# A change to a kernel

A Trainium2 kernel in raw Bass. Each change is traced through the code before it is run; then its result is given, and at the end why.

## The inputs

From the reference program:

~~~python
kernel_name = 'mk_seq_postln_d1_jaxref_r8_bf76f9'
_drawn_inputs = setup_inputs
def setup_inputs(seed: int=0):
    np.random.seed(seed)
    _w = jnp.asarray
    def _L0_attn_setup():
        import jax, jax.numpy as jnp
        import numpy as np
        DIM = 128
        HEADS = 16
        HEAD_DIM = DIM // HEADS
        FEAT = 32
        B, N = (4, 512)
        def _elu1(x):
            return jnp.where(x > 0, x + 1.0, jnp.exp(x))
        key = jax.random.key(seed)
        k_x, k_qkv, k_proj, k_wo, k_bo = jax.random.split(key, 5)
        x = jax.random.normal(k_x, (B, N, DIM), dtype=jnp.float32)
        w_qkv = jax.random.normal(k_qkv, (DIM, 3 * DIM), dtype=jnp.float32) * (1.0 / np.sqrt(DIM))
        proj_matrix = jax.random.normal(k_proj, (HEADS, HEAD_DIM, FEAT), dtype=jnp.float32) * (1.0 / np.sqrt(HEAD_DIM))
        w_out = jax.random.normal(k_wo, (DIM, DIM), dtype=jnp.float32) * (1.0 / np.sqrt(DIM))
        b_out = jax.random.normal(k_bo, (DIM,), dtype=jnp.float32) * 0.01
        return {'x': x, 'w_qkv': w_qkv, 'proj_matrix': proj_matrix, 'w_out': w_out, 'b_out': b_out}
    _L0_attn_in = _L0_attn_setup()
    def _L0_ffn_setup():
        import jax, jax.numpy as jnp
        import numpy as np
        EPS = 1e-12
        def _l2norm(v):
            n = jnp.sqrt(jnp.sum(v * v, axis=-1, keepdims=True))
            return v / jnp.maximum(n, EPS)
        key = jax.random.key(seed)
        ks = jax.random.split(key, 6)
        B, S, D, F, E = (2, 256, 128, 512, 8)
        std = 0.02
        return {'x': jax.random.normal(ks[0], (B, S, D), jnp.float32), 'Wp': jax.random.normal(ks[1], (D, D), jnp.float32) * (1.0 / np.sqrt(D)), 'sim_matrix': jax.random.normal(ks[2], (E, D), jnp.float32) * std, 'temperature': jnp.asarray(1.0, jnp.float32), 'W1': jax.random.normal(ks[3], (E, D, F), jnp.float32) * (1.0 / np.sqrt(D)), 'b1': jnp.zeros((E, F), jnp.float32), 'W2': jax.random.normal(ks[4], (E, F, D), jnp.float32) * (1.0 / np.sqrt(F)), 'b2': jnp.zeros((E, D), jnp.float32)}
    _L0_ffn_in = _L0_ffn_setup()
    _d = {'L0_attn_x': _L0_attn_in['x'], 'L0_attn_w_qkv': _L0_attn_in['w_qkv'], 'L0_attn_proj_matrix': _L0_attn_in['proj_matrix'], 'L0_attn_w_out': _L0_attn_in['w_out'], 'L0_attn_b_out': _L0_attn_in['b_out'], 'L0_ffn_Wp': _L0_ffn_in['Wp'], 'L0_ffn_sim_matrix': _L0_ffn_in['sim_matrix'], 'L0_ffn_temperature': _L0_ffn_in['temperature'], 'L0_ffn_W1': _L0_ffn_in['W1'], 'L0_ffn_b1': _L0_ffn_in['b1'], 'L0_ffn_W2': _L0_ffn_in['W2'], 'L0_ffn_b2': _L0_ffn_in['b2']}
    _x0 = _d['L0_attn_x']
    _d['L0_attn_x'] = jax.random.normal(jax.random.fold_in(jax.random.key(seed), 1), (8, 512, 128), dtype=_x0.dtype)
    del _x0
    return _d
def setup_inputs(seed=0):
    import zlib
    import numpy as np
    out = dict(_drawn_inputs(seed))
    spreads = {'L0_ffn_b1': (0.0, 0.1), 'L0_ffn_b2': (0.0, 0.1)}
    factors = {}
    for name, (base, spread) in spreads.items():
        noise = np.random.default_rng([zlib.crc32(name.encode()), seed]).standard_normal(out[name].shape)
        drawn = base * np.exp(spread * noise) if base else spread * noise
        out[name] = jnp.asarray(drawn.astype(out[name].dtype))
    for name, factor in factors.items():
        out[name] = (out[name] * factor).astype(out[name].dtype)
    return out
~~~

## The kernel

This version passes the check below. Parts that the changes do not touch are left out, as marked.

~~~python
from contextlib import ExitStack
import concourse.bass as bass
from concourse import mybir
F32 = mybir.dt.float32
F32R = mybir.dt.float32r
BF16 = mybir.dt.bfloat16
U32 = mybir.dt.uint32
I32 = mybir.dt.int32
ALU = mybir.AluOpType
ACT = mybir.ActivationFunctionType
AX = mybir.AxisListType
def build_layer(nc, x, w_qkv, proj_matrix, w_out, b_out, wp, sim, temperature, w1, b1, w2, b2, out, comb_dram):
    SEQS, N, D = x.shape
    HEADS, HD, FEAT = proj_matrix.shape
    E, _, F = w1.shape
    P = 128
    T = N // P
    NF = HEADS * FEAT
    FC = NF // P
    HC = HEADS // FC
    G = P // FC
    CH = F // P
    GW = D + E
    TOP = 8
    LN_EPS, DEN_EPS, NORM_EPS = 1e-5, 1e-8, 1e-12
    assert D == P and N == 512 and NF == 512 and F == 512
    XW = D + 4
    PAIRS = 2 * SEQS * N
    CAP = SEQS * N + P
    NT = PAIRS // P + E - 1
    EARLY = 4
    N1 = -(-(2 * N * EARLY - E * (P - 1)) // P)
    N2 = NT - N1
    SEGS = SEQS * E
    BIG = 1.0e9
    MAGIC = 12582912.0
    HALF_UP = 127.0 / 128 - 63.5 / 128
    HALF_DOWN = -63.5 / 128
    CW = F + CH
    BW = CW + D
    XR = 16
    YR = 12
    LOOK = 4
    WR = 3
    ZR = 4
    def last_tile(s):
        return min(2 * N // P * (max(s, EARLY - 1) + 1) + E - 1, NT - 1)
    PE_TAIL = {0: "sums7", 1: "gate6_num7", 2: "expand7", 3: "mix7", 4: "rank6", 7: "x2T7", 9: "gate7", 12: "rank7"}
    ACT_TAIL = {0: "sums7_gate6", 1: "num7", 6: "tanh6", 8: "x2T7", 9: "squares7", 13: "tanh7"}
    DVE_TAIL = {1: "guard6_invert7", 2: "attn7", 3: "top6_stats7", 6: "rows7", 7: "place6", 9: "weigh6", 10: "guard7",
                11: "top7", 12: "place7", 14: "list_a", 15: "weigh7", 16: "list_b", 17: "list_c", 18: "list_d"}
    PADS_AT = 12
    Y_EARLY = 8
    C_AT = {0: 47, 1: 51, 2: 55, 3: 59, 4: 63, 5: 67, 6: 71}
    C_AGGR, C_SHIFT, C_ROWS, C_STORE = 6, 9, 10, 13
    with ExitStack() as ctx:
        def sb(name, shape, dt=F32):
            return ctx.enter_context(nc.sbuf_tensor(name, shape, dt))
        def sem(name):
            return ctx.enter_context(nc.semaphore(name))
        xs_dram = nc.dram_tensor("routed_rows", (E * CAP, XW), F32, kind="Internal").ap()
        y_dram = nc.dram_tensor("expert_rows", (PAIRS, D), F32, kind="Internal").ap()
# ... lines 63 to 70 left out
        center = sb("center", [P, D])
# ... lines 72 to 77 left out
        wqkv_raw = sb("wqkv_raw", [P, 3 * D])
# ... lines 79 to 95 left out
        sim_s = sb("sim_s", [E, 4])
        inv_temp = sb("inv_temp", [E, 1])
        simT = sb("simT", [P, E])
        gate_w = sb("gate_w", [P, GW])
        w2_sb = sb("w2_sb", [P, E * F])
        b1_rows = sb("b1_rows", [E * CH, P])
        w1_sb = sb("w1_sb", [P, E, BW])
        w1_flat = w1_sb[:, :, :].rearrange("p e f -> p (e f)")
        x_tok = sb("x_tok", [P, 2, T, D])
        xT = sb("xT", [P, 2, N])
        xT_hi, xT_lo = sb("xT_hi", [P, 2, N], F32R), sb("xT_lo", [P, 2, N], F32R)
        v_tok = sb("v_tok", [P, T * D])
        expo = sb("expo", [P, 2, 2 * NF])
        relu = sb("relu", [P, 2, 2 * NF])
        k_feat = sb("k_feat", [P, T, NF])
        q_feat = sb("q_feat", [P, FC, N])
        kv_m = sb("kv_m", [P, 2, P])
        kv_w = sb("kv_w", [P, P])
        ks_w = sb("ks_w", [P, FC * (G + HC)])
# ... lines 115 to 171 left out
        pair = [ctx.enter_context(nc.psum_tensor(f"pair{i}", [P, 2, N], F32)) for i in range(2)]
        B = [pair[0][:, 0, :], pair[0][:, 1, :], pair[1][:, 0, :], pair[1][:, 1, :]]
        B += [ctx.enter_context(nc.psum_tensor(f"bank{i}", [P, N], F32))[:, :] for i in range(4, 8)]
# ... lines 175 to 178 left out
        s_dest = sem("s_dest")
        s_ones = sem("s_ones")
        s_proj_bd = sem("s_proj_bd")
        s_wqkT_ps, s_wqkT = sem("s_wqkT_ps"), sem("s_wqkT")
        s_fold, s_fold_hi, s_fold_lo = sem("s_fold"), sem("s_fold_hi"), sem("s_fold_lo")
        s_sim, s_sim_root = sem("s_sim"), sem("s_sim_root")
        s_cols_ps, s_cols, s_b1_cols = sem("s_cols_ps"), sem("s_cols"), sem("s_b1_cols")
        s_gfold, s_gw = sem("s_gfold"), sem("s_gw")
        s_x_in = [sem("s_x_in0"), sem("s_x_in1")]
        s_xT, s_xT_sb, s_xT_hi, s_xT_lo = sem("s_xT"), sem("s_xT_sb"), sem("s_xT_hi"), sem("s_xT_lo")
        s_v, s_v_tok = sem("s_v"), sem("s_v_tok")
        s_pre, s_relu, s_feat = sem("s_pre"), sem("s_relu"), sem("s_feat")
        s_kv, s_kv_m, s_kv_T, s_kv_w = sem("s_kv"), sem("s_kv_m"), sem("s_kv_T"), sem("s_kv_w")
        s_num, s_num_sb, s_den, s_den_sb, s_inv = (
            sem("s_num"), sem("s_num_sb"), sem("s_den"), sem("s_den_sb"), sem("s_inv"))
        s_spread, s_attnT = sem("s_spread"), sem("s_attnT")
        s_mask4, s_wo_c, s_bo, s_bo3 = sem("s_mask4"), sem("s_wo_c"), sem("s_bo"), sem("s_bo3")
        s_mix, s_ln1, s_rs1, s_x2 = sem("s_mix"), sem("s_ln1"), sem("s_rs1"), sem("s_x2")
        s_x2T, s_x2T_sb = sem("s_x2T"), sem("s_x2T_sb")
        s_gate, s_sq, s_nc, s_in_norm = sem("s_gate"), sem("s_sq"), sem("s_nc"), sem("s_in_norm")
        s_scores, s_best, s_gap, s_tanh = sem("s_scores"), sem("s_best"), sem("s_gap"), sem("s_tanh")
# ... lines 200 to 215 left out
        x_view = x.rearrange("s (p t) d -> s p t d", t=T)
        out_view = out.rearrange("s (p t) d -> s p t d", t=T)
        y_view = y_dram.rearrange("(s p t k) d -> s p t k d", p=P, t=T, k=2)
        def cols(t):
            return slice(t * P, (t + 1) * P)
        def x2T_bank(s):
            return B[4] if s < SEQS - 1 else B[5]
        def gate_banks(s):
            return (B[4], B[5]) if s < SEQS - 1 else (B[6], B[7])
        def rank_bank(s):
            return B[7] if s < SEQS - 1 else B[5]
        def wait_if(eng, semaphore, value):
            if value > 0:
                eng.wait_ge(semaphore, value)
        def listed(i):
            return (tab1, i) if i < N1 else (tab2, i - N1)
        def wait_listed(eng, i):
            if i == 0:
                eng.wait_ge(s_tab1, 1)
            if i == N1:
                eng.wait_ge(s_tab2, 1)
        block = ctx.enter_context(nc.Block())
        @block.sync
        def _(sp):
            def load_x(s):
                wait_if(sp, s_xT, s - 1)
                sp.dma_start(x_tok[:, s % 2, :, :], x_view[s]).then_inc(s_x_in[s % 2], 16)
            def load_tile(i):
                wait_listed(sp, i)
                if i == 0:
                    sp.wait_ge(s_sc0, 64 * EARLY)
                    sp.wait_ge(s_sc1, 64 * EARLY)
                if i == N1:
                    sp.wait_ge(s_sc0, 64 * SEQS)
                    sp.wait_ge(s_sc1, 64 * SEQS)
                    sp.wait_ge(s_pads, 16 * E)
                if i >= XR:
                    sp.wait_ge(s_ysc[(i - XR) % YR], 16 * ((i - XR) // YR + 1))
                tab, j = listed(i)
                row = sp.value_load(tab[j:j + 1, 2:3], min_val=0, max_val=E * CAP - P)
                sp.dma_start(xt[:, i % XR, :], xs_dram[bass.ds(row, P), :]).then_inc(s_xt[i % XR], 16)
            def write_pad(e):
                if e == 0:
                    sp.wait_ge(s_pad_row, 1)
                row = sp.value_load(pad_row[0:1, e:e + 1], min_val=0, max_val=E * CAP - P)
                sp.dma_start(xs_dram[bass.ds(row, P), :], pad_rows[:, :]).then_inc(s_pads, 16)
            def load_y(s):
                for r in range(YR):
                    sp.wait_ge(s_ysc[r], 16 * ((last_tile(s) - r) // YR + 1))
                wait_if(sp, s_z, T * (s - 1))
                sp.dma_start(yb[:, s % 2, :, :, :], y_view[s]).then_inc(s_yb[s % 2], 16)
            def load_last(t):
                s = SEQS - 1
                if t == 0:
                    for r in range(YR):
                        sp.wait_ge(s_ysc[r], 16 * ((NT - 1 - r) // YR + 1))
                    sp.wait_ge(s_z, T * (s - 1))
                sp.dma_start(yb[:, s % 2, t, :, :], y_view[s, :, t, :, :]).then_inc(s_yb_last[t], 16)
            def store_last(i):
                s = SEQS - 1
                sp.wait_ge(s_norm, 2 * s + i + 1)
                sp.dma_start(out_view[s, :, 2 * i:2 * i + 2, :], z[:, s % ZR, 2 * i:2 * i + 2, :])\
                    .then_inc(s_out[s % ZR], 16)
            def store(s):
                sp.wait_ge(s_norm, 2 * s + 2)
                sp.dma_start(out_view[s], z[:, s % ZR, :, :]).then_inc(s_out[s % ZR], 16)
            sp.dma_start(wqkv_raw[:, :], w_qkv).then_inc(s_in_qkv, 16)
            sp.dma_start(proj_raw[:, :], proj_matrix.rearrange("h i f -> (h i) f")).then_inc(s_in_qkv, 16)
            load_x(0)
# ... lines 285 to 291 left out
            sp.dma_start(w1_sb[:, :, 0:F], w1.rearrange("e d f -> d e f")).then_inc(s_in_w1, 16)
            sp.dma_start(w2_sb[:, :].rearrange("p (e c d) -> p e c d", e=E, c=CH),
                         w2.rearrange("e (c p) d -> p e c d", p=P)).then_inc(s_in_w2, 16)
            sp.dma_start(w1_sb[:, :, CW:BW], b2.partition_broadcast(P)).then_inc(s_in_bias, 16)
            for s in range(2, SEQS):
                load_x(s)
            for i in range(LOOK):
                load_tile(i)
            for i in range(NT + 14):
                if 0 <= i - PADS_AT < E:
                    write_pad(i - PADS_AT)
                if i + LOOK < NT:
                    load_tile(i + LOOK)
                for s in range(SEQS - 1):
                    if i == C_AT[s] - 3:
                        load_y(s)
                    if i == C_AT[s] + C_STORE:
                        store(s)
                if i == NT + 4:
                    for t in range(T):
# ... lines 312 to 318 left out
            def root_ln1(s):
                pool.wait_ge(s_ln1, 3 * s + 3)
                nc.gpsimd.tensor_tensor(rs1[:, :], ve1[:, :], minus_half[:, :], ALU.pow).then_inc(s_rs1, 1)
            def root_norm(s):
                pool.wait_ge(s_nc, s + 1)
                nc.gpsimd.tensor_tensor(inv_norm[:, :], norm_c[:, :], minus_half[:, :], ALU.pow).then_inc(s_in_norm, 1)
            def root_ln2(s):
                pool.wait_ge(s_ln2, 2 * s + 2)
                nc.gpsimd.tensor_tensor(rs2[:, s % 2, :], ve2[:, s % 2, :], minus_half[:, :], ALU.pow).then_inc(s_rs2, 1)
            def root_last(i):
                s = SEQS - 1
                ts = slice(2 * i, 2 * i + 2)
                pool.wait_ge(s_ln2, 2 * s + 2 * i + 2)
                nc.gpsimd.tensor_tensor(rs2[:, s % 2, ts], ve2[:, s % 2, ts], minus_half[:, ts], ALU.pow)\
                    .then_inc(s_rs2, 1)
            def scatter_rows(s, k, semaphore, ts):
                for t in ts:
                    pool.indirect_dma_start(
                        out=xs_dram, out_offset=bass.IndirectOffsetOnAxis(ap=slot_of[:, s, t, k:k + 1], axis=0),
                        in_=x2[:, s * T + t, :], in_offset=None, bounds_check=E * CAP - 1, oob_is_err=False)\
                        .then_inc(semaphore, 16)
            def first_choice(s, ts):
                if 0 in ts:
                    pool.wait_ge(s_x2, s + 1)
                    pool.wait_ge(s_slots, s + 1)
                    wait_if(pool, s_sc0, 64 * s)
                scatter_rows(s, 0, s_sc0, ts)
            def second_choice(s, ts):
                if 0 in ts:
                    pool.wait_ge(s_sc0, 64 * (s + 1))
                    nc.gpsimd.iota(x2_i[:, s * T:(s + 1) * T, D], [[2, T]], base=2 * N * s + 1,
                                   channel_multiplier=2 * T).then_inc(s_bump, 1)
                    pool.wait_ge(s_bump, s + 1)
                    wait_if(pool, s_sc1, 64 * s)
                scatter_rows(s, 1, s_sc1, ts)
            def scatter_y(i):
                pool.wait_ge(s_y, i + 1)
                pool.indirect_dma_start(
                    out=y_dram, out_offset=bass.IndirectOffsetOnAxis(ap=xt_u[:, i % XR, D:D + 1], axis=0),
                    in_=y_sb[:, i % YR, :], in_offset=None, bounds_check=PAIRS - 1, oob_is_err=False)\
                    .then_inc(s_ysc[i % YR], 16)
# ... lines 360 to 441 left out
            root_last(0)
            root_last(1)
        @block.tensor
        def _(pe):
            def three(dst, w_hi, w_lo, m_hi, m_lo, start=True, stop=True):
                nc.tensor.matmul(dst, w_hi, m_hi, start=start, stop=False)
                nc.tensor.matmul(dst, w_hi, m_lo, start=False, stop=False)
                return nc.tensor.matmul(dst, w_lo, m_hi, start=False, stop=stop)
            def transpose_x(s):
                pe.wait_ge(s_x_in[s % 2], 16 * (s // 2) + 16)
                wait_if(pe, s_scores, s - 2)
                for t in range(T):
                    mm = nc.tensor.transpose(B[4][:, cols(t)], x_tok[:, s % 2, t, :], ident[:, :])
                mm.then_inc(s_xT, 1)
            def values(s):
                pe.wait_ge(s_xT_sb, s + 1)
                for t in range(T):
                    mm = nc.tensor.matmul(B[4][:, cols(t)], xT[:, s % 2, cols(t)], wqkv_raw[:, 2 * D:3 * D],
                                          start=True, stop=True)
                mm.then_inc(s_v, 1)
            def keys(s, i, j):
                if i == 0 and j == 0:
                    pe.wait_ge(s_xT_lo, s + 1)
                if j == 0:
                    wait_if(pe, s_relu, 4 * (s - 1) + 3 + i)
                t = cols(2 * i + j)
                mm = three(pair[1 - i][:, j, :], xT_hi[:, s % 2, t], xT_lo[:, s % 2, t], wk_hi[:, :], wk_lo[:, :])
                if j == 1:
                    mm.then_inc(s_pre, 1)
            def queries(s, i, j):
                if j == 0:
                    pe.wait_ge(s_relu, 4 * s + i + 1)
                c = cols(2 * i + j)
                mm = three(pair[1 - i][:, j, :], wq_hi[:, c], wq_lo[:, c], xT_hi[:, s % 2, :], xT_lo[:, s % 2, :])
                if j == 1:
                    mm.then_inc(s_pre, 1)
            def sums(s):
                pe.wait_ge(s_feat, 4 * s + 2)
                pe.wait_ge(s_v_tok, s + 1)
                wait_if(pe, s_scores, s - 1)
                if s == 0:
                    pe.wait_ge(s_ones, 4)
                for w in range(2):
                    for t in range(T):
                        for c in range(FC):
                            at = t * D + c * G
                            rows = v_tok[:, at:at + G] if w == 0 else ones_g[:, :]
                            mm = nc.tensor.matmul(B[5][c * G:(c + 1) * G, w * P:(w + 1) * P], rows, k_feat[:, t, cols(c)],
                                                  start=(t == 0), stop=(t == T - 1))
                mm.then_inc(s_kv, 1)
            def transpose_sums(s):
                pe.wait_ge(s_kv_m, s + 1)
                for w in range(2):
                    mm = nc.tensor.transpose(B[5][:, cols(w)], kv_m[:, w, :], ident[:, :])
                mm.then_inc(s_kv_T, 1)
            def numerators(s):
                pe.wait_ge(s_feat, 4 * s + 4)
                pe.wait_ge(s_kv_w, s + 1)
                wait_if(pe, s_x2, s)
                for c in range(FC):
                    mm = nc.tensor.matmul(B[6][c * G:(c + 1) * G, :], kv_w[:, c * G:(c + 1) * G], q_feat[:, c, :],
                                          start=True, stop=True)
                mm.then_inc(s_num, 1)
            def denominators(s):
                pe.wait_ge(s_feat, 4 * s + 4)
                pe.wait_ge(s_kv_w, s + 1)
                if s == 0:
                    pe.wait_ge(s_gw, 2)
                if s >= 2:
                    pe.wait_ge(s_pos, 4 * (s - 2) + 2)
                for c in range(FC):
                    for t in range(T):
                        mm = nc.tensor.matmul(B[7][t * G:(t + 1) * G, 0:P], ks_w[:, c * G:(c + 1) * G], q_feat[:, c, cols(t)],
                                              start=(c == 0), stop=(c == FC - 1))
                mm.then_inc(s_den, 1)
            def expand(s):
                pe.wait_ge(s_inv, s + 1)
                if s == 0:
                    pe.wait_ge(s_ones, 5)
                for t in range(T):
                    mm = nc.tensor.matmul(B[7][:, cols(t)], spread[:, t, :], inv_den[:, :], start=True, stop=True)
                mm.then_inc(s_spread, 1)
            def mix_x(s):
                pe.wait_ge(s_num_sb, s + 1)
                if s == 0:
                    pe.wait_ge(s_bo3, 1)
                    pe.wait_ge(s_ones, 6)
                nc.tensor.matmul(B[6], ones_b[0:3, :], bo3[:, :, :].rearrange("k t d -> k (t d)"), start=True, stop=False)
                for t in range(T):
                    nc.tensor.matmul(B[6][:, cols(t)], xT[:, s % 2, cols(t)], center[:, :], start=False, stop=False)
            def mix_heads(s):
                pe.wait_ge(s_attnT, s + 1)
                if s == 0:
                    pe.wait_ge(s_wo_c, 3)
                for t in range(T):
                    mm = nc.tensor.matmul(B[6][:, cols(t)], attnT[:, cols(t)], wo_c[:, :], start=False, stop=(t == T - 1))
                mm.then_inc(s_mix, 1)
            def transpose_x2(s):
                pe.wait_ge(s_x2, s + 1)
                if s < SEQS - 1:
                    pe.wait_ge(s_v_tok, min(s + 3, SEQS))
                else:
                    pe.wait_ge(s_scores, SEQS - 1)
                for t in range(T):
                    mm = nc.tensor.transpose(x2T_bank(s)[:, cols(t)], x2[:, s * T + t, 0:D], ident[:, :])
                mm.then_inc(s_x2T, 1)
            def gate(s):
                pe.wait_ge(s_x2T_sb, s + 1)
                if s < SEQS - 1:
                    pe.wait_ge(s_kv_w, s + 2)
                else:
                    pe.wait_ge(s_pos, 4 * (s - 1) + 2)
                for t in range(T):
                    at = t % 2 * GW
                    mm = nc.tensor.matmul(gate_banks(s)[t // 2][:, at:at + GW], x2T[:, cols(t)], gate_w[:, :],
                                          start=True, stop=True)
                mm.then_inc(s_gate, 1)
            def rank(s):
                pe.wait_ge(s_member, 3 * s + 3)
                pe.wait_ge(s_dest, 14)
                W = (T + 1) * E
                nc.tensor.matmul(rank_bank(s)[:, 0:W], tri[:, :], member[:, 1:T + 2, :].rearrange("p t e -> p (t e)"),
                                 start=True, stop=False)
                nc.tensor.matmul(rank_bank(s)[:, 0:W], ones_b[:, :],
                                 member[:, T + 2:2 * T + 3, :].rearrange("p t e -> p (t e)"),
                                 start=False, stop=True).then_inc(s_rank, 1)
            def keep_warm(n, bank):
                for _ in range(n):
                    nc.tensor.transpose(bank[:, 0:P], ident[:, :], ident[:, :])
# ... lines 571 to 573 left out
            for i in range(2):
                mm = nc.tensor.transpose(B[6][:, cols(i)], wqkv_raw[:, cols(i)], ident[:, :])
            mm.then_inc(s_wqkT_ps, 1)
            transpose_x(0)
            pe.wait_ge(s_wqkT, 1)
# ... lines 579 to 601 left out
            pe.wait_ge(s_cols, 1)
            nc.tensor.matmul(B[7][:, 0:E], wp_raw[:, :], simT[:, :], start=True, stop=True).then_inc(s_gfold, 1)
            sums(0)
            for s in range(1, SEQS):
# ... lines 606 to 616 left out
                denominators(r)
                numerators(r)
                for j in range(2):
                    queries(s, 0, j)
                expand(r)
                mix_x(r)
                for j in range(2):
                    queries(s, 1, j)
                mix_heads(r)
                if s + 1 < SEQS:
                    transpose_x(s + 1)
                if q >= 0:
                    rank(q)
                sums(s)
            def transpose_tile(i):
                pe.wait_ge(s_xt[i % XR], 16 * (i // XR) + 16)
                wait_if(pe, s_tT_sb, i)
                nc.tensor.transpose(B[2][:, 0:P], xt[:, i % XR, 0:D], ident[:, :]).then_inc(s_tT, 1)
            def up(i):
                pe.wait_ge(s_w1_t, i + 1)
                pe.wait_ge(s_tT_sb, i + 1)
                wait_if(pe, s_gelu, i - 1)
                for c in range(CH):
                    mm = nc.tensor.matmul(B[i % 2][:, cols(c)], w1_t[:, i % WR, cols(c)], xtT[:, i % 2, :],
                                          start=True, stop=True)
                mm.then_inc(s_up, 1)
            def down(i):
                wait_listed(pe, i)
# ... lines 645 to 650 left out
                if i == 1:
                    pe.wait_ge(s_scores, SEQS - 1)
                for c in range(CH):
                    rows = w2_sb[:, c * D:]
                    mm = nc.tensor.matmul(B[3 + i % 2][:, 0:D], h[:, i % 2, cols(c)], rows[:, bass.ds(offset, D)],
                                          start=(c == 0), stop=(c == CH - 1))
                mm.then_inc(s_down, 1)
            for i in range(NT + 2):
                at = PE_TAIL.get(i)
# ... lines 660 to 681 left out
                if 0 <= i - 1 < NT:
                    up(i - 1)
                if 0 <= i - 2 < NT:
                    down(i - 2)
        @block.scalar
        def _(act):
            def load_table(function):
                nc.scalar.activation(table_probe[:, :], minus_half[:, 0:1], function)
            def take_x(s):
                act.wait_ge(s_xT, s + 1)
                wait_if(act, s_pre, 4 * (s - 1))
                nc.scalar.activation(xT[:, s % 2, :], B[4], ACT.Copy).then_inc(s_xT_sb, 1)
                act.wait_ge(s_xT_sb, s + 1)
                nc.scalar.activation(xT_hi[:, s % 2, :], xT[:, s % 2, :], ACT.Copy).then_inc(s_xT_hi, 1)
            def exps(s, i):
                act.wait_ge(s_pre, 4 * s + i + 1)
                wait_if(act, s_feat, 4 * s + i - 1)
                src = pair[1 - i % 2][:, :, :].rearrange("p j n -> p (j n)")
                nc.scalar.activation(expo[:, i % 2, :], src, ACT.Exp)
                nc.scalar.activation(relu[:, i % 2, :], src, ACT.Relu).then_inc(s_relu, 1)
            def take_values(s):
                act.wait_ge(s_v, s + 1)
                nc.scalar.activation(v_tok[:, :], B[4], ACT.Copy).then_inc(s_v_tok, 1)
            def take_sums(s):
                act.wait_ge(s_kv_T, s + 1)
                if s == 0:
                    act.wait_ge(s_ones, 4)
                nc.scalar.activation(kv_w[:, :], B[5][:, 0:P], ACT.Copy)
                nc.scalar.activation(ks_w[:, :].rearrange("p (c w) -> p c w", c=FC)[:, :, 0:HC],
                                     B[5][:, P:2 * P].rearrange("p (c h i) -> p c h i", c=FC, i=HD)[:, :, :, 0], ACT.Copy)\
                    .then_inc(s_kv_w, 1)
            def take_numerators(s):
                act.wait_ge(s_num, s + 1)
                wait_if(act, s_attnT, s)
                nc.scalar.activation(num[:, :], B[6], ACT.Copy).then_inc(s_num_sb, 1)
            def take_x2(s):
                act.wait_ge(s_x2T, s + 1)
                wait_if(act, s_gate, s)
                nc.scalar.activation(x2T[:, :], x2T_bank(s), ACT.Copy).then_inc(s_x2T_sb, 1)
            def square_norms(s):
                act.wait_ge(s_gate, s + 1)
                wait_if(act, s_nc, s)
                for t in range(T):
                    at = t % 2 * GW
                    ins = nc.scalar.activation(squares[:, t, :], gate_banks(s)[t // 2][:, at:at + D], ACT.Square,
                                               accum_out=norm_sq[:, t:t + 1])
                ins.then_inc(s_sq, 1)
            def gap_to_tanh(s):
                act.wait_ge(s_gap, s + 1)
                nc.scalar.activation(gap_tanh[:, :], gap[:, :], ACT.Tanh, scale=0.5).then_inc(s_tanh, 1)
            act.wait_ge(s_const, 8)
            load_table(ACT.Exp)
            act.wait_ge(s_wqkT_ps, 1)
            nc.scalar.activation(wqkT[:, :, :].rearrange("p i d -> p (i d)"), B[6][:, 0:2 * P], ACT.Copy)\
                .then_inc(s_wqkT, 1)
            take_x(0)
            act.wait_ge(s_fold, 1)
            nc.scalar.activation(wk_hi[:, :], B[7], ACT.Copy).then_inc(s_fold_hi, 1)
            act.wait_ge(s_fold, 2)
            nc.scalar.activation(wq_hi[:, :], B[5], ACT.Copy).then_inc(s_fold_hi, 1)
            exps(0, 0)
            exps(0, 1)
            act.wait_ge(s_cols_ps, 1)
            nc.scalar.activation(simT[:, :], B[6][:, P:P + E], ACT.Copy).then_inc(s_cols, 1)
            nc.scalar.activation(w1_sb[:, :, F:CW], B[6][:, P + E:P + E + E * CH].rearrange("p (e c) -> p e c", e=E),
                                 ACT.Copy).then_inc(s_b1_cols, 1)
            nc.scalar.activation(gate_w[:, 0:D], B[6][:, 0:D], ACT.Copy).then_inc(s_gw, 1)
            exps(0, 2)
            take_x(1)
            exps(0, 3)
            act.wait_ge(s_gfold, 1)
            nc.scalar.activation(gate_w[:, D:GW], B[7][:, 0:E], ACT.Copy).then_inc(s_gw, 1)
            for s in range(1, SEQS):
                r, q = s - 1, s - 2
# ... lines 756 to 770 left out
            def gelu(i):
                act.wait_ge(s_up, i + 1)
                wait_if(act, s_down, i - 1)
                for c in range(CH):
                    ins = nc.scalar.activation(h[:, i % 2, cols(c)], B[i % 2][:, cols(c)], ACT.Gelu,
                                               bias=w1_t[:, i % WR, F + c:F + c + 1])
                ins.then_inc(s_gelu, 1)
            def last_rows(s, i):
                if i == 0:
                    act.wait_ge(s_nm2, s + 1)
                for t in (2 * i, 2 * i + 1):
                    ins = nc.scalar.activation(z[:, s % ZR, t, :], z[:, s % ZR, t, :], ACT.Identity,
                                               scale=rs2[:, s % 2, t:t + 1], bias=nm2[:, s % 2, t:t + 1])
                ins.then_inc(s_norm, 1)
# ... lines 785 to 802 left out
                    gelu(i - 1)
                for s in range(SEQS - 1):
                    if C_ROWS <= i - C_AT[s] < C_ROWS + 2:
                        last_rows(s, i - C_AT[s] - C_ROWS)
            for i in range(2):
                act.wait_ge(s_nm2, SEQS + i)
                last_rows(SEQS - 1, i)
        @block.vector
        def _(dve):
            def x_low(s):
                dve.wait_ge(s_xT_hi, s + 1)
                wait_if(dve, s_pre, 4 * (s - 1))
                nc.vector.tensor_tensor(xT_lo[:, s % 2, :], xT[:, s % 2, :], xT_hi[:, s % 2, :].bitcast(F32),
                                        ALU.subtract).then_inc(s_xT_lo, 1)
            def features(s, i):
                dve.wait_ge(s_relu, 4 * s + i + 1)
                if i < 2:
                    wait_if(dve, s_kv, s)
                    dst = k_feat[:, 2 * i:2 * i + 2, :]
                else:
                    wait_if(dve, s_num, s)
                    dst = q_feat[:, 2 * i - 4:2 * i - 2, :]
                nc.vector.scalar_tensor_tensor(
                    out=dst.rearrange("p j n -> p (j n)"), in0=expo[:, i % 2, :], scalar=1.0, in1=relu[:, i % 2, :],
                    op0=ALU.min, op1=ALU.add).then_inc(s_feat, 1)
            def mask_sums(s):
                dve.wait_ge(s_kv, s + 1)
                wait_if(dve, s_kv_T, s)
                nc.vector.tensor_tensor(kv_m[:, :, :].rearrange("p w (h f) -> p w h f", h=HC),
                                        B[5][:, 0:2 * P].rearrange("p (w h f) -> p w h f", w=2, h=HC),
                                        mask4[:, :].unsqueeze(1).unsqueeze(3).broadcast_to([P, 2, HC, FEAT]),
                                        ALU.mult).then_inc(s_kv_m, 1)
            def invert(s):
                dve.wait_ge(s_den, s + 1)
                nc.vector.tensor_scalar(den[:, :], B[7][:, 0:P], DEN_EPS, None, ALU.add).then_inc(s_den_sb, 1)
                dve.wait_ge(s_den_sb, s + 1)
                nc.vector.reciprocal(inv_den[:, :], den[:, :]).then_inc(s_inv, 1)
            def normalize_heads(s):
                dve.wait_ge(s_num_sb, s + 1)
                dve.wait_ge(s_spread, s + 1)
                wait_if(dve, s_mix, s)
                nc.vector.tensor_tensor(attnT[:, :], num[:, :], B[7], ALU.mult).then_inc(s_attnT, 1)
            def row_statistics(s):
                dve.wait_ge(s_mix, s + 1)
                for t in range(T):
                    ins = nc.vector.bn_stats(st1[:, t, :], B[6][:, cols(t)])
                ins.then_inc(s_ln1, 1)
                dve.wait_ge(s_ln1, 3 * s + 1)
                for t in range(T):
                    ins = nc.vector.bn_aggr(mv1[:, t, :], st1[:, t, :])
                ins.then_inc(s_ln1, 1)
                dve.wait_ge(s_ln1, 3 * s + 2)
                nc.vector.tensor_scalar(ve1[:, :], mv1[:, :, 1], LN_EPS, None, ALU.add).then_inc(s_ln1, 1)
            def norm_rows(s):
                dve.wait_ge(s_rs1, s + 1)
                nc.vector.tensor_tensor(x2[:, s * T:(s + 1) * T, 0:D], B[6].rearrange("p (t d) -> p t d", t=T),
                                        rs1[:, :].unsqueeze(2).broadcast_to([P, T, D]), ALU.mult).then_inc(s_x2, 1)
            def guard_norms(s):
                dve.wait_ge(s_sq, s + 1)
                nc.vector.tensor_scalar(norm_c[:, :], norm_sq[:, :], NORM_EPS ** 2, None, ALU.max).then_inc(s_nc, 1)
            def top_two(s):
                dve.wait_ge(s_in_norm, s + 1)
                for i in range(2):
                    ins = nc.vector.tensor_tensor(
                        scores[:, 2 * i:2 * i + 2, :],
                        gate_banks(s)[i][:, 0:2 * GW].rearrange("p (t g) -> p t g", g=GW)[:, :, D:GW],
                        inv_norm[:, 2 * i:2 * i + 2].unsqueeze(2).broadcast_to([P, 2, E]), ALU.mult)
                ins.then_inc(s_scores, 1)
                dve.wait_ge(s_scores, s + 1)
                for t in range(T):
                    ins = nc.vector.max(best[:, t, :], scores[:, t, :])
# ... lines 874 to 894 left out
            def weigh(s):
                dve.wait_ge(s_tanh, s + 1)
                nc.vector.tensor_scalar(probs[:, s, :, 0], gap_tanh[:, :], 0.5, 0.5, ALU.mult, ALU.add)
                nc.vector.tensor_scalar(probs[:, s, :, 1], gap_tanh[:, :], -0.5, 0.5, ALU.mult, ALU.add)
# ... lines 899 to 948 left out
            def second_list_counts():
                nc.vector.tensor_tensor(cnt[:, :, :], pos0[:, :, :],
                                        e_cap[:, :].unsqueeze(1).broadcast_to([P, SEQS + 1, E]), ALU.subtract)\
                    .then_inc(s_list2, 1)
                nc.vector.tensor_copy(pad_row[:, :], pos0[:, SEQS, :]).then_inc(s_pad_row, 1)
                dve.wait_ge(s_list2, 1)
                nc.vector.tensor_scalar(nt_a[:, :, :], cnt[:, :, :], 1.0 / P, HALF_UP, ALU.mult, ALU.add)\
                    .then_inc(s_list2, 1)
# ... lines 957 to 991 left out
            def second_list_table():
                dve.wait_ge(s_list2, 13)
                nc.vector.tensor_reduce(sum2[:, :], val2[:, :, :], AX.X, ALU.add).then_inc(s_list2, 1)
                dve.wait_ge(s_list2, 14)
                nc.vector.tensor_scalar(tab2[:, 0:1], sum2[:, 0:1], float(F), None, ALU.mult).then_inc(s_list2, 1)
                nc.vector.tensor_scalar(tab2[:, 1:2], sum2[:, 0:1], float(BW), None, ALU.mult).then_inc(s_list2, 1)
                nc.vector.scalar_tensor_tensor(out=tab2[:, 2:3], in0=part_f[:, :], scalar=float(P), in1=sum2[:, 1:2],
                                               op0=ALU.mult, op1=ALU.add).then_inc(s_list2, 1)
                dve.wait_ge(s_list2, 17)
                nc.vector.tensor_copy(tab2[:, 3:4], part_f[:, :]).then_inc(s_tab2, 1)
# ... lines 1002 to 1043 left out
            dve.wait_ge(s_bo, 5)
            nc.vector.tensor_copy(bo_h[:, 1, :], bo_f[:, 1, :]).then_inc(s_bo, 1)
            dve.wait_ge(s_bo, 6)
            nc.vector.tensor_tensor(bo_f[:, 2, :], bo_f[:, 1, :], bo_h[:, 1, :], ALU.subtract).then_inc(s_bo, 1)
            nc.vector.tensor_scalar(bo_f[:, 3, :], bo_h[:, 0, :], ident[0:3, 0:1], None, ALU.mult).then_inc(s_bo, 1)
            dve.wait_ge(s_bo, 8)
            nc.vector.scalar_tensor_tensor(out=bo_f[:, 3, :], in0=bo_h[:, 1, :], scalar=ident[0:3, 1:2], in1=bo_f[:, 3, :],
                                           op0=ALU.mult, op1=ALU.add).then_inc(s_bo, 1)
            x_low(1)
            features(0, 2)
            dve.wait_ge(s_bo, 9)
            nc.vector.scalar_tensor_tensor(out=bo3[:, :, :], in0=bo_f[:, 2:3, :].broadcast_to([3, T, D]),
                                           scalar=ident[0:3, 2:3], in1=bo_f[:, 3:4, :].broadcast_to([3, T, D]),
                                           op0=ALU.mult, op1=ALU.add).then_inc(s_bo3, 1)
            dve.wait_ge(s_mask4, 1)
            mask_sums(0)
            features(0, 3)
            for s in range(1, SEQS):
                r, q = s - 1, s - 2
                invert(r)
                if q >= 0:
                    guard_norms(q)
                features(s, 0)
                normalize_heads(r)
                if q >= 0:
                    top_two(q)
                features(s, 1)
                row_statistics(r)
                if s + 1 < SEQS:
                    x_low(s + 1)
                features(s, 2)
                mask_sums(s)
                norm_rows(r)
                if q >= 0:
                    place(q)
                features(s, 3)
                if q >= 0:
                    weigh(q)
                if q == EARLY - 1:
                    first_list()
            shift = {}
            def take_tile(i):
                dve.wait_ge(s_tT, i + 1)
                wait_if(dve, s_up, i - 1)
                nc.vector.tensor_copy(xtT[:, i % 2, :], B[2][:, 0:P]).then_inc(s_tT_sb, 1)
            def take_w1(i):
                wait_listed(dve, i)
                tab, j = listed(i)
                shift[i] = dve.value_load(tab[j:j + 1, 1:2], min_val=0, max_val=(E - 1) * BW)
                if i == 0:
                    dve.wait_ge(s_in_w1, 16)
                    dve.wait_ge(s_b1_cols, 1)
                wait_if(dve, s_gelu, i - WR + 1)
                nc.vector.tensor_copy(w1_t[:, i % WR, :], w1_flat[:, bass.ds(shift[i], CW)]).then_inc(s_w1_t, 1)
            def take_y(i):
                dve.wait_ge(s_down, i + 1)
                if i >= YR:
                    dve.wait_ge(s_ysc[i % YR], 16 * (i // YR))
                if i == 0:
                    dve.wait_ge(s_in_bias, 16)
                flat = w1_flat[:, CW:]
                nc.vector.tensor_tensor(y_sb[:, i % YR, :], B[3 + i % 2][:, 0:D], flat[:, bass.ds(shift[i], D)], ALU.add)\
                    .then_inc(s_y, 1)
                del shift[i]
            def weigh_first(s, t):
                if s == SEQS - 1:
                    dve.wait_ge(s_yb_last[t], 16)
                elif t == 0:
                    dve.wait_ge(s_yb[s % 2], 16 * (s // 2) + 16)
                if t == 0 and s >= ZR:
                    dve.wait_ge(s_out[s % ZR], 16 * (s // ZR))
                nc.vector.scalar_tensor_tensor(
                    out=z[:, s % ZR, t, :], in0=yb[:, s % 2, t, 0, :], scalar=probs[:, s, t, 0:1],
                    in1=x2[:, s * T + t, 0:D], op0=ALU.mult, op1=ALU.add).then_inc(s_z0, 1)
            def weigh_second(s, t):
                dve.wait_ge(s_z0, T * s + t + 1)
                nc.vector.scalar_tensor_tensor(
                    out=z[:, s % ZR, t, :], in0=yb[:, s % 2, t, 1, :], scalar=probs[:, s, t, 1:2],
                    in1=z[:, s % ZR, t, :], op0=ALU.mult, op1=ALU.add).then_inc(s_z, 1)
            def last_stats(s, t):
                dve.wait_ge(s_z, T * s + t + 1)
                nc.vector.bn_stats(st2[:, s % 2, t, :], z[:, s % ZR, t, :]).then_inc(s_st2, 1)
            def last_moments(s):
                dve.wait_ge(s_st2, T * s + T)
                wait_if(dve, s_norm, 2 * (s - 1))
                for t in range(T):
                    ins = nc.vector.bn_aggr(mv2[:, s % 2, t, :], st2[:, s % 2, t, :])
                ins.then_inc(s_ln2, 1)
                dve.wait_ge(s_ln2, 2 * s + 1)
                nc.vector.tensor_scalar(ve2[:, s % 2, :], mv2[:, s % 2, :, 1], LN_EPS, None, ALU.add).then_inc(s_ln2, 1)
            def shift_rows(s):
                dve.wait_ge(s_rs2, s + 1)
                nc.vector.scalar_tensor_tensor(out=nm2[:, s % 2, :], in0=mv2[:, s % 2, :, 0], scalar=-1.0, in1=rs2[:, s % 2, :],
                                               op0=ALU.mult, op1=ALU.mult).then_inc(s_nm2, 1)
            def blend(s, k):
                if 0 <= k < T:
                    weigh_first(s, k)
                if 0 <= k - 1 < T:
                    weigh_second(s, k - 1)
                if 0 <= k - 2 < T:
                    last_stats(s, k - 2)
                if k == C_AGGR:
                    last_moments(s)
                if k == C_SHIFT:
                    shift_rows(s)
# ... lines 1149 to 1187 left out
            def last_half(i):
                s = SEQS - 1
                ts = slice(2 * i, 2 * i + 2)
                dve.wait_ge(s_st2, T * s + 2 * i + 2)
                for t in (2 * i, 2 * i + 1):
                    ins = nc.vector.bn_aggr(mv2[:, s % 2, t, :], st2[:, s % 2, t, :])
                ins.then_inc(s_ln2, 1)
                dve.wait_ge(s_ln2, 2 * s + 2 * i + 1)
                nc.vector.tensor_scalar(ve2[:, s % 2, ts], mv2[:, s % 2, ts, 1], LN_EPS, None, ALU.add)\
                    .then_inc(s_ln2, 1)
            def shift_half(i):
                s = SEQS - 1
                ts = slice(2 * i, 2 * i + 2)
                dve.wait_ge(s_rs2, s + i + 1)
                nc.vector.scalar_tensor_tensor(out=nm2[:, s % 2, ts], in0=mv2[:, s % 2, ts, 0], scalar=-1.0,
                                               in1=rs2[:, s % 2, ts], op0=ALU.mult, op1=ALU.mult).then_inc(s_nm2, 1)
# ... lines 1204 to 1221 left out
_INS = ["L0_attn_x", "L0_attn_w_qkv", "L0_attn_proj_matrix", "L0_attn_w_out", "L0_attn_b_out", "L0_ffn_Wp",
        "L0_ffn_sim_matrix", "L0_ffn_temperature", "L0_ffn_W1", "L0_ffn_b1", "L0_ffn_W2", "L0_ffn_b2"]
def kernel(**inputs):
# ... lines 1225 to 1230 left out
    for name in _INS:
# ... lines 1232 to 1235 left out
        args.append(nc.dram_tensor(f"in_{name}_dram", a.shape, _mybir.dt.from_np(a.dtype), kind="ExternalInput").ap())
    shape = inputs["L0_attn_x"].shape
    out = nc.dram_tensor("out_0_dram", shape, _mybir.dt.float32, kind="ExternalOutput").ap()
    scratch = nc.dram_tensor("comb_scratch", (inputs["L0_ffn_sim_matrix"].shape[0], shape[1]), _mybir.dt.float32,
# ... lines 1240 to 1244 left out
~~~

## The check

Each version is built for the chip and then run in the instruction-level simulator with its race detector on. The run must end, and the outputs must be finite and agree with the reference within bounds. A version can fail by a data race, a semaphore race, a deadlock, NaN or inf, wrong values, a read of memory that it has not written, or a refusal by the build. The simulator fills memory that was never written with NaN and refuses most reads of bytes that still belong to an earlier tile.

## Change 1, to the kernel above

~~~diff
--- before.py
+++ after.py
@@ -38,9 +38,11 @@
     HALF_DOWN = -63.5 / 128
     CW = F + CH
     BW = CW + D
-    XR = 16
+    BK = 32
+    XN = 3
+    XR = 24
     YR = 12
-    LOOK = 4
+    LOOK = 9
     WR = 3
     ZR = 4
     def last_tile(s):
@@ -49,7 +51,7 @@
     ACT_TAIL = {0: "sums7_gate6", 1: "num7", 6: "tanh6", 8: "x2T7", 9: "squares7", 13: "tanh7"}
     DVE_TAIL = {1: "guard6_invert7", 2: "attn7", 3: "top6_stats7", 6: "rows7", 7: "place6", 9: "weigh6", 10: "guard7",
                 11: "top7", 12: "place7", 14: "list_a", 15: "weigh7", 16: "list_b", 17: "list_c", 18: "list_d"}
-    PADS_AT = 12
+    PADS_AT = 14
     Y_EARLY = 8
     C_AT = {0: 47, 1: 51, 2: 55, 3: 59, 4: 63, 5: 67, 6: 71}
     C_AGGR, C_SHIFT, C_ROWS, C_STORE = 6, 9, 10, 13
@@ -102,7 +104,8 @@
         w1_sb = sb("w1_sb", [P, E, BW])
         w1_flat = w1_sb[:, :, :].rearrange("p e f -> p (e f)")
         x_tok = sb("x_tok", [P, 2, T, D])
-        xT = sb("xT", [P, 2, N])
+        x_blk = sb("x_blk", [P, 2, T, D])
+        xT = sb("xT", [P, XN, N])
         xT_hi, xT_lo = sb("xT_hi", [P, 2, N], F32R), sb("xT_lo", [P, 2, N], F32R)
         v_tok = sb("v_tok", [P, T * D])
         expo = sb("expo", [P, 2, 2 * NF])
@@ -185,6 +188,7 @@
         s_cols_ps, s_cols, s_b1_cols = sem("s_cols_ps"), sem("s_cols"), sem("s_b1_cols")
         s_gfold, s_gw = sem("s_gfold"), sem("s_gw")
         s_x_in = [sem("s_x_in0"), sem("s_x_in1")]
+        s_x_blk = [sem("s_x_blk0"), sem("s_x_blk1")]
         s_xT, s_xT_sb, s_xT_hi, s_xT_lo = sem("s_xT"), sem("s_xT_sb"), sem("s_xT_hi"), sem("s_xT_lo")
         s_v, s_v_tok = sem("s_v"), sem("s_v_tok")
         s_pre, s_relu, s_feat = sem("s_pre"), sem("s_relu"), sem("s_feat")
@@ -238,8 +242,16 @@
         @block.sync
         def _(sp):
             def load_x(s):
-                wait_if(sp, s_xT, s - 1)
-                sp.dma_start(x_tok[:, s % 2, :, :], x_view[s]).then_inc(s_x_in[s % 2], 16)
+                if s < 2:
+                    sp.dma_start(x_tok[:, s, :, :], x_view[s]).then_inc(s_x_in[s], 16)
+                    return
+                if s >= 4:
+                    sp.wait_ge(s_xT_sb, s - 1)
+                for a in range(P // BK):
+                    for t in range(T):
+                        sp.dma_start(x_blk[a * BK:(a + 1) * BK, s % 2, t, :].rearrange("j (b i) -> j b i", i=BK),
+                                     x_view[s, :, t, a * BK:(a + 1) * BK].rearrange("(b j) i -> j b i", j=BK))\
+                            .then_inc(s_x_blk[s % 2], 16)
             def load_tile(i):
                 wait_listed(sp, i)
                 if i == 0:
@@ -298,8 +310,9 @@
             for i in range(LOOK):
                 load_tile(i)
             for i in range(NT + 14):
-                if 0 <= i - PADS_AT < E:
-                    write_pad(i - PADS_AT)
+                if i == PADS_AT:
+                    for e in range(E):
+                        write_pad(e)
                 if i + LOOK < NT:
                     load_tile(i + LOOK)
                 for s in range(SEQS - 1):
@@ -448,15 +461,15 @@
                 nc.tensor.matmul(dst, w_hi, m_lo, start=False, stop=False)
                 return nc.tensor.matmul(dst, w_lo, m_hi, start=False, stop=stop)
             def transpose_x(s):
-                pe.wait_ge(s_x_in[s % 2], 16 * (s // 2) + 16)
-                wait_if(pe, s_scores, s - 2)
+                pe.wait_ge(s_x_in[s], 16)
                 for t in range(T):
                     mm = nc.tensor.transpose(B[4][:, cols(t)], x_tok[:, s % 2, t, :], ident[:, :])
                 mm.then_inc(s_xT, 1)
             def values(s):
                 pe.wait_ge(s_xT_sb, s + 1)
+                wait_if(pe, s_scores, s - 2)
                 for t in range(T):
-                    mm = nc.tensor.matmul(B[4][:, cols(t)], xT[:, s % 2, cols(t)], wqkv_raw[:, 2 * D:3 * D],
+                    mm = nc.tensor.matmul(B[4][:, cols(t)], xT[:, s % XN, cols(t)], wqkv_raw[:, 2 * D:3 * D],
                                           start=True, stop=True)
                 mm.then_inc(s_v, 1)
             def keys(s, i, j):
@@ -528,7 +541,7 @@
                     pe.wait_ge(s_ones, 6)
                 nc.tensor.matmul(B[6], ones_b[0:3, :], bo3[:, :, :].rearrange("k t d -> k (t d)"), start=True, stop=False)
                 for t in range(T):
-                    nc.tensor.matmul(B[6][:, cols(t)], xT[:, s % 2, cols(t)], center[:, :], start=False, stop=False)
+                    nc.tensor.matmul(B[6][:, cols(t)], xT[:, s % XN, cols(t)], center[:, :], start=False, stop=False)
             def mix_heads(s):
                 pe.wait_ge(s_attnT, s + 1)
                 if s == 0:
@@ -623,8 +636,6 @@
                 for j in range(2):
                     queries(s, 1, j)
                 mix_heads(r)
-                if s + 1 < SEQS:
-                    transpose_x(s + 1)
                 if q >= 0:
                     rank(q)
                 sums(s)
@@ -688,11 +699,12 @@
             def load_table(function):
                 nc.scalar.activation(table_probe[:, :], minus_half[:, 0:1], function)
             def take_x(s):
-                act.wait_ge(s_xT, s + 1)
+                if s < 2:
+                    act.wait_ge(s_xT, s + 1)
+                    nc.scalar.activation(xT[:, s % XN, :], B[4], ACT.Copy).then_inc(s_xT_sb, 1)
                 wait_if(act, s_pre, 4 * (s - 1))
-                nc.scalar.activation(xT[:, s % 2, :], B[4], ACT.Copy).then_inc(s_xT_sb, 1)
                 act.wait_ge(s_xT_sb, s + 1)
-                nc.scalar.activation(xT_hi[:, s % 2, :], xT[:, s % 2, :], ACT.Copy).then_inc(s_xT_hi, 1)
+                nc.scalar.activation(xT_hi[:, s % 2, :], xT[:, s % XN, :], ACT.Copy).then_inc(s_xT_hi, 1)
             def exps(s, i):
                 act.wait_ge(s_pre, 4 * s + i + 1)
                 wait_if(act, s_feat, 4 * s + i - 1)
@@ -809,10 +821,15 @@
                 last_rows(SEQS - 1, i)
         @block.vector
         def _(dve):
+            def transpose_blocks(s):
+                dve.wait_ge(s_x_blk[s % 2], 16 * T * (P // BK) * (s // 2))
+                wait_if(dve, s_mix, s - XN + 1)
+                nc.vector.transpose(xT[:, s % XN, :], x_blk[:, s % 2, :, :].rearrange("p t d -> p (t d)"))\
+                    .then_inc(s_xT_sb, 1)
             def x_low(s):
                 dve.wait_ge(s_xT_hi, s + 1)
                 wait_if(dve, s_pre, 4 * (s - 1))
-                nc.vector.tensor_tensor(xT_lo[:, s % 2, :], xT[:, s % 2, :], xT_hi[:, s % 2, :].bitcast(F32),
+                nc.vector.tensor_tensor(xT_lo[:, s % 2, :], xT[:, s % XN, :], xT_hi[:, s % 2, :].bitcast(F32),
                                         ALU.subtract).then_inc(s_xT_lo, 1)
             def features(s, i):
                 dve.wait_ge(s_relu, 4 * s + i + 1)
@@ -1050,6 +1067,7 @@
             nc.vector.scalar_tensor_tensor(out=bo_f[:, 3, :], in0=bo_h[:, 1, :], scalar=ident[0:3, 1:2], in1=bo_f[:, 3, :],
                                            op0=ALU.mult, op1=ALU.add).then_inc(s_bo, 1)
             x_low(1)
+            transpose_blocks(2)
             features(0, 2)
             dve.wait_ge(s_bo, 9)
             nc.vector.scalar_tensor_tensor(out=bo3[:, :, :], in0=bo_f[:, 2:3, :].broadcast_to([3, T, D]),
@@ -1071,6 +1089,8 @@
                 row_statistics(r)
                 if s + 1 < SEQS:
                     x_low(s + 1)
+                if s + 2 < SEQS:
+                    transpose_blocks(s + 2)
                 features(s, 2)
                 mask_sums(s)
                 norm_rows(r)
~~~

### Trace

1. The hunks in diff order:
 - Constants: `BK = 32`, `XN = 3`, `XR` 16→24, `LOOK` 4→9.
 - `PADS_AT` 12→14.
 - Buffers: new `x_blk` [P,2,T,D]; `xT` grows from two slots to three.
 - Semaphores: new pair `s_x_blk`.
 - `load_x`: sequences 0 and 1 load as before; later ones use 16 small DMAs into `x_blk`.
 - SP loop: all eight `write_pad` calls at one trip.
 - `transpose_x`: waits `s_x_in[s]`; its `s_scores` wait moves to `values`, which reads `xT[:, s % XN]`.
 - `mix_x`: same index change. The PE loop loses `transpose_x(s + 1)`.
 - `take_x`: the copy from B[4] only for s<2; `xT_hi` reads `s % XN`.
 - DVE: new `transpose_blocks`, called for 2 before the loop and for s+2 inside; `x_low` reads `s % XN`.

2. Does the block layout give the old `xT`? The old value was `xT[d, t*128+p] = x_view[s, p, t, d]`. The DMA for (a, t) writes `x_blk[32a+j, t, 32b+i] = x_view[s, 32b+j, t, 32a+i]`. The Trainium skill says the Vector transpose works on independent 32×32 blocks, SBUF to SBUF. Each block stays in place, so out[32a+i, 128t+32b+j] = in[32a+j, 128t+32b+i] = x_view[s, 32b+j, t, 32a+i]. With d=32a+i and p=32b+j this is the old value. For a=3, t=3, b=3 the indices end at partition 127, column 511. Both DMA sides are [32,4,32], and the SBUF side takes its partitions from dim 0 only. The four a values and four t values cover all of the slot, so no byte of `x_blk` is read unwritten.

3. Operands: the transpose reads [128,512] fp32 in SBUF and writes [128,512] fp32 in SBUF, both dims multiples of 32. The Trainium skill does not say that fp32 is excluded. There is no PSUM operand and no second SBUF input.

4. Semaphore counts for `s_x_blk`. Each sequence adds 16·16 = 256. The wait is `16 * T * (P // BK) * (s // 2)`: s=2 gives 256, s=3 gives 256 on the other semaphore, s=4 gives 512, s=6 gives 768, s=7 gives 768. Can increments of s=4 help meet the wait of s=2? `load_x(4)` waits `s_xT_sb` ≥ 3, which is the completion of `transpose_blocks(2)`, issued after its wait passed. No mixing, and the full total covers every DMA. The same wait orders the overwrite of `x_blk` slot 0 after its read. `load_x(7)` waits for 6, which is `transpose_blocks(5)`, the user of slot 1.

5. `s_xT_sb` now has two producers. ACT gives 1 and 2. DVE gives 3 after `x_low(1)`, which waits `s_xT_hi` ≥ 2; ACT raised that only after its own wait on `s_xT_sb` ≥ 2. So 1, 2, 3 come in order, and later ones are all on the DVE queue.

6. Reuse of `xT` slots. `transpose_blocks(3)` at s=1 writes slot 0, and waits `s_mix` ≥ 1. Its old readers are `values(0)` and `mix_x(0)`, ahead of `mix_heads(0)` on PE, where matmuls complete in order. The ACT copy to `xT_hi` is covered by the wait in `x_low(0)`, and `x_low(0)` itself finished before `keys(0)`, hence before `s_mix`. Middle trip s=4: blocks(6) writes slot 0, used by sequence 3, and waits `s_mix` ≥ 4. Last, s=5: blocks(7) writes slot 1, used by 4, and waits for 5. `transpose_blocks(2)` has a virgin slot, so its missing wait is harmless. `x_low(s+1)` reads another slot than the one written next to it.

7. `xT_hi` and `xT_lo` still have two slots. `take_x(s)` keeps `wait_if(act, s_pre, 4 * (s - 1))` ahead of the copy, so all keys and queries of s-2 are done; `x_low` has the same wait. For s<2 that value is 0 or negative, so moving the B[4] copy ahead of it loses nothing.

8. B[4] without the in-loop `transpose_x`. Who orders `values(2)` after `take_values(1)` reads the bank? `sums(1)` precedes it on PE and waits `s_v_tok` ≥ 2. In general `sums(s-1)` waits for s. Does `values(s)` overwrite gate scores still being read? It waits `s_scores` ≥ s-2, so `top_two(s-3)` is done, and that implies that the x2T copy and the squares of s-3 are done as well. `transpose_x2(s-2)` waits `s_v_tok` ≥ s+1, so it must lie behind `values(s)`, whose data has been taken. For the tail, `transpose_x2(6)` waits for 8, and `sums(7)` waits `s_scores` ≥ 6. The bank is ordered.

9. The removed call also told ACT, through `s_xT`, how far PE had come. Overwrites by ACT that might have leaned on this: `v_tok` follows `s_v`, raised after `sums(s-1)` on PE; `kv_w` follows `s_kv_T`, behind `numerators(q)`; `num` waits `s_attnT`; `expo` and `relu` wait `s_feat`. None needs the lost wait. `rank(q)`, now directly behind `mix_heads(r)`, waits `s_member`, and B[7] was read by `normalize_heads(r)` before `s_attnT`.

10. Can the new chain deadlock? `take_x(2)` needs `transpose_blocks(2)`, before the DVE loop, which needs `load_x(2)`, which has no wait. `take_x(s+1)` at trip s needs blocks(s+1), issued in trip s-1. `transpose_blocks(s+2)` waits for a `s_mix` value that `row_statistics(r)` has already met. `load_x(4..7)` wait for blocks(2..5), none of which needs a later SP item. The SP lines between the first loads are left out in part.

11. The tail. NT = 64+7 = 71, N1 = ceil(3080/128) = 25. Tiles 0 to 8 load before the loop. At trip 14 SP has issued tiles through 22 and then blocks for `s_pad_row`, made by DVE's "list_a" at trip 14, which needs roughly tile 14. At trip 16 tile 25 waits `s_tab2`, made at DVE trip 18; tiles through 24 are out by then. `s_pads` ≥ 128 is requested at trip 16, after all pads are issued at trip 14. No cycle results. The bodies of the second list are partly left out.

12. The ring. Tile 24 (trip 15) waits `s_ysc[0]` ≥ 16, the scatter of tile 0; tile 70 waits `s_ysc[46 % 12]` ≥ 64, the scatter of tile 46. That scatter follows the PE read of the same slot through `s_y`, and reads the offsets itself. Could a later scatter on the semaphore fill in? Tile i-12 scatters only after `take_y(i-12)` waited for the scatter of i-24. The PE wait `16 * (i // XR) + 16` follows the new XR. Every printed index uses XR, though the declarations of `xt` and `s_xt` are left out.

13. Pads against early tile reads: first-list reads were interleaved with pad writes earlier too, so disjoint rows are needed both ways. N1 counts only full tiles of four sequences: 4096 pairs less at most 8·127 rows, rounded up to 25. Pad rows start at `pos0[:, SEQS, :]`, the end of each expert's rows, beyond any full tile.

14. Space grows by 4096 (`x_blk`), 2048 (`xT`) and presumably 8·132·4 = 4224 (`xt`) bytes per partition. The total cannot be formed from the printed declarations; the large ones do not suggest a tight fit against about 208 KiB.

15. Weighing: no fault was found. The riskiest new access is the DVE write into `xT[:, s % XN]` over a slot that PE still reads in `mix_x`; `wait_if(dve, s_mix, s - XN + 1)` closes it. What is left is the unseen declarations, the SBUF total and the fp32 block transpose. The forecast is a pass.

Verdict before the run: it passes the check (chance of passing: 87 in 100).

### Result

The version passed the check.

## Why change 1 passed

A near version deadlocked:

~~~text
DeadlockException: Deadlock detected!
simulate(): machine quiescent with 24 timeline(s) still parked — deadlock:
  Core 0: ACT waits for DVE, DVE waits for ACT.
  Core 0: ACT is stuck at I-6564 (Activation, kernel.py:707): s_xT_sb (Sem127) is 2 and must be >= 3. DVE I-7378 (StreamTranspose, kernel.py:827) would add 1, but comes 3 instructions after I-7374, where DVE is stuck; 4 more instructions would add to it.
  Core 0: DVE is stuck at I-7374 (EventSemaphore, just before kernel.py:832): s_xT_hi (Sem128) is 2 and must be >= 3. ACT I-6564 (Activation, kernel.py:707) would add 1, but ACT is stuck at it; 5 more instructions would add to it.
[cut]
~~~

From that version to this one:

~~~diff
--- before.py
+++ after.py
@@ -1068,4 +1068,5 @@
                                            op0=ALU.mult, op1=ALU.add).then_inc(s_bo, 1)
             x_low(1)
+            transpose_blocks(2)
             features(0, 2)
             dve.wait_ge(s_bo, 9)
~~~

The fragile spot is the order on the Vector queue, because `xT` for sequence 2 onward now comes from that queue and no longer from ACT. `x_low(2)`, in the loop at s=1, waits `s_xT_hi` ≥ 3. Only `take_x(2)` gives that value, and it first waits `s_xT_sb` ≥ 3. ACT raises `s_xT_sb` only to 2, so the third increment must come from a transpose issued ahead of `x_low(2)`. The line `transpose_blocks(2)` after `x_low(1)` does this. In the loop, `transpose_blocks(s + 2)` keeps the same lead of one trip.

The near version lacks that one line. Its message shows ACT at I-6564 with `s_xT_sb` at 2, needing 3, and DVE at I-7374 with `s_xT_hi` at 2, needing 3. The transpose that would add 1, I-7378, stands behind the stuck wait on the same queue. It is likely `transpose_blocks(3)`; the "4 more instructions" then fit sequences 4 to 7.

The rule comes from the code and the message: an in-order queue cannot reach a producer that stands behind its own wait.

Data order holds as well. `wait_if(dve, s_mix, s - XN + 1)` protects reused `xT` slots, and `load_x` waits `s_xT_sb` ≥ s-1 before it refills `x_blk`.

The trace in hindsight. The forecast was right. Step 10 decided it: `take_x(2)` needs `transpose_blocks(2)`, placed before the DVE loop, and trip s needs a block transpose issued in trip s-1. That is the chain which the near version breaks. Step 15 named slot reuse in `xT` as the riskiest access; the near run shows the issue order to be at least as fragile.



Step 10 left part of the SP load order open, step 11 the second-list bodies, step 12 the declarations of `xt` and `s_xt`, step 14 the SBUF total and step 3 the fp32 transpose. The pass settles these for the build and the simulator; an fp32 block transpose on a chip is not run.

To carry over. When a producer moves onto the queue of an engine that also consumes its result through another engine, count the semaphore for the first trip: the producer of that value must be issued ahead of the wait that depends on it.
